# A change to a kernel

A Trainium2 kernel in raw Bass. Each change is traced through the code before it is run; then its result is given, and at the end why.

## The inputs

The reference program's inputs, by name, type and shape:

~~~text
L0_attn_x: float32 [2, 4096, 512]
L0_attn_Wq: float32 [512, 512]
L0_attn_Wk: float32 [512, 512]
L0_attn_Wv: float32 [512, 512]
L0_attn_Wa: float32 [512, 16]
L0_attn_ba: float32 [16]
L0_attn_Wb: float32 [512, 16]
L0_attn_bb: float32 [16]
L0_attn_Wg: float32 [512, 512]
L0_attn_Wo: float32 [512, 512]
L0_attn_g_norm: float32 [512]
L0_ffn_slot_init: float32 [64, 512]
L0_ffn_slot_scale: float32 [64, 1]
L0_ffn_w1: float32 [256, 1024]
L0_ffn_b1: float32 [256]
L0_ffn_w2: float32 [64, 256]
L0_ffn_b2: float32 [64]
L0_ffn_gru_wih: float32 [1536, 512]
L0_ffn_gru_whh: float32 [1536, 512]
L0_ffn_gru_bih: float32 [1536]
L0_ffn_gru_bhh: float32 [1536]
L0_ffn_wv: float32 [512, 512]
L0_ffn_bv: float32 [512]
L0_ffn_wo: float32 [512, 512]
L0_ffn_bo: float32 [512]
L0_ffn_tau: float32 [1]
~~~

## The kernel

This version passes the check below. Parts that the changes do not touch are left out, as marked.

~~~python
import numpy as np
import concourse.bass as bass
from concourse import mybir
from concourse.alu_op_type import AluOpType as ALU
from contextlib import ExitStack
f32 = mybir.dt.float32
i32 = mybir.dt.int32
ACT = mybir.ActivationFunctionType
AX = mybir.AxisListType
B, T, D = 2, 4096, 512
H, HD = 16, 32
NS, HID = 64, 256
P = 128
KC = D // P
NT = T // P
CH = 32
NC = P // CH
BIG = -3.0e38
def build(nc, x, Wq, Wk, Wv, Wa, ba, Wb, bb, Wg, Wo, g_norm, slot_init, slot_scale, w1, b1, w2, b2,
          wih, whh, bih, bhh, wv, bv, wo, bo, tau, out):
    ctx = ExitStack()
    with ctx:
        def sb(name, cols, dt=f32):
            return ctx.enter_context(nc.sbuf_tensor(name, [P, cols], dt))
        def sem(name):
            return ctx.enter_context(nc.semaphore(name))
        def sem2(name):
            return [sem(f"{name}{b}") for b in range(B)]
        x2_dram = nc.dram_tensor("x2_scratch", (B, NT, P, D), f32, kind="Internal").ap()
        at_dram = [nc.dram_tensor(f"alphaT_scratch{m}", (NT, P, P), f32, kind="Internal").ap() for m in range(2)]
        n_dram = nc.dram_tensor("n_scratch", (B, H, P, CH), f32, kind="Internal").ap()
        y_dram = nc.dram_tensor("y_scratch", (B, H, P, CH), f32, kind="Internal").ap()
        wih_dram = nc.dram_tensor("wihT_scratch", (P, 12 * D), f32, kind="Internal").ap()
        vo_dram = nc.dram_tensor("voT_scratch", (P, KC * D), f32, kind="Internal").ap()
# ... lines 35 to 37 left out
        w_ab = sb("w_ab", KC * 2 * H)
# ... lines 39 to 47 left out
        before = sb("before", P)
        upto = sb("upto", P)
        after = sb("after", P)
# ... lines 51 to 54 left out
        ab_bias = sb("ab_bias", 2 * H)
# ... lines 56 to 68 left out
        xnT = [sb(f"xnT{b}", D) for b in range(B)]
# ... lines 70 to 89 left out
        def heads(t, n=1):
            return t[:, 0:n * D].rearrange("p (h e) -> p h e", h=H)
        def bc(col):
            return col.unsqueeze(2).to_broadcast([P, H, HD])
        def allheads(mask):
            return mask.unsqueeze(1).to_broadcast([P, H, HD])
        SMALL = {}
        at = 0
# ... lines 98 to 104 left out
        def s(b, name):
            o, n = SMALL[name]
            return sm[b][:, o:o + n]
# ... lines 108 to 111 left out
        AB = [ctx.enter_context(nc.psum_tensor(f"AB{b}", [P, 1024], f32)) for b in range(B)]
        C = [ctx.enter_context(nc.psum_tensor(f"C{b}", [P, 512], f32)) for b in range(B)]
        ST = [ctx.enter_context(nc.psum_tensor(f"ST{b}", [P, 512], f32)) for b in range(B)]
        A = [AB[b][:, 0:512] for b in range(B)]
        Bk = [AB[b][:, 512:1024] for b in range(B)]
        ld = sem("ld")
        ring_in = [sem(f"ring_in{r}") for r in range(4)]
# ... lines 119 to 121 left out
        dve_own, pool_own, act_own = sem("dve_own"), sem("pool_own"), sem("act_own")
        xin_in, at_in, x2_st, at_st = sem2("xin_in"), sem("at_in"), sem2("x2_st"), sem("at_st")
        each = ("ffn_ps x1 bn xn xT_ps xnT k_ps v_ps ab_ps q_ps g_ps ssk kn v_ev qsq ssq q_ev "
                "zi gate e4 dec_ps draw d33 gram_ps s_ps scp y_ps yq "
                "y3 yT_ps yT x2 rbn rrs rxn rxT_ps rxnT h_ps hT lg_ps top ex al").split()
        shared = ("uw qg wo_ps ksq rs rk rq ez ln la be tanh rhsd cum_ps kd kqt kp qaT yv yrs ysq nn gq_ps "
                  "uw_ps kbd pt qe y1_ps xhold ghold rqh").split()
        S = {n: sem2(n) for n in each}
        S.update({n: [sem(n)] * B for n in shared})
        def both(i, b):
            return 2 * i - 1 + b
        sl_ps, sacc, aT_ps, aT = sem("sl_ps"), sem("sacc"), sem("aT_ps"), sem("aT")
        n_out, n_in, y_out, y_in = sem("n_out"), sem("n_in"), sem("y_out"), sem("y_in")
        eye_set, inv, wih_st, wih_in = sem("eye_set"), sem("inv"), sem("wih_st"), sem("wih_in")
# ... lines 136 to 138 left out
        def stand_alone(e):
            e.sem_inc(carriers, 1)
        class Own:
            def __init__(self, e, sm_):
                self.e, self.sem, self.base, self.n = e, sm_, 0, 0
            def __call__(self, ins):
                ins.then_inc(self.sem, 1)
                self.n += 1
                self.e.wait_ge(self.sem, self.base + self.n)
        jobs = []
        for j in range(2):
            jobs.append((w1[j * P:(j + 1) * P, 0:D], P, KC, ("w1", j)))
        jobs.append((w2, NS, 2, ("w2", 0)))
        for j in range(4):
            jobs.append((wo[j * P:(j + 1) * P, :], P, KC, ("wo", j)))
# ... lines 154 to 158 left out
        NJ = len(jobs)
        HSJ = [j for j in range(NJ) if jobs[j][3][0] == "hs"][0]
        rings = [kn[0], kn[1], qs[0], qs[1]]
        tps = [A[0], A[1], Bk[0], Bk[1]]
        woT = vk[0]
        hsT = gate[0]
        whh_ring = [gate[1], dr[0]]
        wih_region = [(kqT[0], 2), (kqT[1], 2), (qg[0], 2), (qg[1], 2), (bd[1], 4)]
        def wihT_at(k, j):
            n = 3 * k + j
            for buf, cols in wih_region:
                if n < cols:
                    return buf[:, n * D:(n + 1) * D]
                n -= cols
        def woT_at(k):
            return (vk[0], vk[1])[k // 2][:, (k % 2) * D:(k % 2 + 1) * D]
        def dest(j):
            kind, r = jobs[j][3]
            if kind == "w1":
                return w1T[:, :].rearrange("p (k n) -> p k n", k=KC)[:, :, r * P:(r + 1) * P]
            if kind == "w2":
                return w2T[:, :].rearrange("p (k n) -> p k n", k=2)
            if kind == "hs":
                return hsT[:, :].rearrange("p (k n) -> p k n", k=KC)
            if kind == "whh":
                return whh_ring[r % 2][:, :].rearrange("p (k n) -> p k n", k=KC)
            return None
        LD = 16 * 20
        b1c = ss[0]
        wvn = [pk[k // 2][:, (k % 2) * D:(k % 2 + 1) * D] for k in range(KC)]
        w1b = [nblk[:, 0:D], nblk[:, D:2 * D]]
        bhh_t, bih_t = (yblk, xnT[0]), (qa[1], xnT[1])
        bv_c, bo_t = ss[1], u[1]
        mean_t, prod_t = scr[0], scr[1]
        ssc = sm[0][:, 0:1]
        taut = sm[0][:, 1:2]
        def ring_user(j, n):
            seen = 0
            for jj in range(NJ):
                if jobs[jj][0] is not None:
                    if seen == n - 4:
                        return jj + 1
                    seen += 1
        def ring_no(j):
            return sum(1 for jj in range(j) if jobs[jj][0] is not None)
        def diagonal(b, c):
            return bd[b][CH * c:CH * (c + 1), :].rearrange("p (h m) -> p h m", h=H)[:, :, CH * c:CH * (c + 1)]
        def gh_part(pe, mm, r, j):
            pe.wait_ge(wt_ev, HSJ + 2 + r)
            if r >= 2:
                pe.wait_ge(gh_ev, r - 1)
            for k in range(KC):
                last = mm(C[r % 2][:, 0:P], hsT[:, k * P:(k + 1) * P], whh_ring[r % 2][:, k * P:(k + 1) * P],
                          start=(k == 0), stop=(k == KC - 1))
            last.then_inc(gh_ps, 1)
        giT, gr, gz, gn, ht, hTT = kn[0], qs[0], qs[1], gate[0], gate[1], kn[1]
        NMID = 4
        def mid(e, m):
            o_pe, o_act, o_dve = 4 * m, 5 * m, 7 * m
            if e is nc.tensor:
                mm, tr = nc.tensor.matmul, nc.tensor.transpose
                e.wait_ge(mid_dve, o_dve + 1)
                e.wait_ge(aT, NT * (m + 1))
                for k in range(KC):
                    last = tr(Bk[0][:, k * P:(k + 1) * P], ht[:, k * P:(k + 1) * P], ident[:, :])
                last.then_inc(mid_pe, 1)
                e.wait_ge(mid_act, o_act + 1)
                if m == 1:
                    e.wait_ge(wih_in, 16 * (len(wih_region) + 1))
                for j, dst in enumerate((A[0], A[1], C[0])):
                    for k in range(KC):
                        last = mm(dst[:, :], giT[:, k * P:(k + 1) * P], wihT_at(k, j),
                                  start=(k == 0), stop=(k == KC - 1))
                last.then_inc(mid_pe, 1)
                e.wait_ge(mid_dve, o_dve + 6)
                for k in range(KC):
                    last = tr(Bk[0][:, k * P:(k + 1) * P], ht[:, k * P:(k + 1) * P], ident[:, :])
                last.then_inc(mid_pe, 1)
                e.wait_ge(mid_act, o_act + 5)
                for k in range(KC):
                    last = mm(Bk[1][:, :], hTT[:, k * P:(k + 1) * P], voT[:, k * D:(k + 1) * D],
                              start=(k == 0), stop=(k == KC - 1))
                last.then_inc(mid_pe, 1)
                e.wait_ge(mid_dve, o_dve + 7)
            elif e is nc.scalar:
                act = nc.scalar.activation
                e.wait_ge(mid_pe, o_pe + 1)
                act(giT[:, :], Bk[0][:, :], ACT.Copy).then_inc(mid_act, 1)
                e.wait_ge(mid_dve, o_dve + 2)
                act(gr[:, :], gr[:, :], ACT.Sigmoid).then_inc(mid_act, 1)
                e.wait_ge(mid_dve, o_dve + 3)
                act(gz[:, :], gz[:, :], ACT.Sigmoid).then_inc(mid_act, 1)
                e.wait_ge(mid_dve, o_dve + 4)
                act(gn[:, :], gn[:, :], ACT.Tanh).then_inc(mid_act, 1)
                e.wait_ge(mid_pe, o_pe + 3)
                act(hTT[:, :], Bk[0][:, :], ACT.Copy).then_inc(mid_act, 1)
        @block.sync
        def _(sp):
            def load(dst, src):
                sp.dma_start(dst, src, allow_slow_non_contiguous=True).then_inc(ld, 16)
            load(hs[0:NS, :], slot_init)
            load(hs[NS:P, :], slot_init)
            load(ssc[0:NS, :], slot_scale)
            load(ssc[NS:P, :], slot_scale)
            load(taut, tau.partition_broadcast(P))
            load(b1c[:, 0:2], b1.rearrange("(j p) -> p j", p=P))
            load(b2s[:, :], b2.partition_broadcast(P))
            load(bv_c[:, 0:KC], bv.rearrange("(j p) -> p j", p=P))
            load(bo_t[:, :], bo.partition_broadcast(P))
            load(ab_bias[:, 0:H], ba.partition_broadcast(P))
            load(ab_bias[:, H:2 * H], bb.partition_broadcast(P))
            load(gcol[:, :], g_norm.rearrange("(j p) -> p j", p=P))
            load(bih_t[0][:, :], bih[0:2 * D].partition_broadcast(P))
# ... lines 272 to 290 left out
            for m, w in enumerate((Wk, Wv, Wq, Wg)):
                load(w4[:, :, m, :], w.rearrange("(k p) n -> p k n", p=P))
            wab = w_ab[:, :].rearrange("p (k m n) -> p k m n", k=KC, m=2)
            for m, w in enumerate((Wa, Wb)):
                load(wab[:, :, m, :], w.rearrange("(k p) n -> p k n", p=P))
            def load_x(src, n, i, free):
                for b in range(B):
                    if free is not None:
                        sp.wait_ge(free[b], i)
                    sp.dma_start(xin[b][:, :], src[b, bass.ds(n, 1), :, :].rearrange("o p d -> (o p) d"))\
                        .then_inc(xin_in[b], 16)
            def store_at(m, n, count):
                sp.wait_ge(aT, count)
                sp.dma_start(at_dram[m][bass.ds(n, 1), :, :].rearrange("o p d -> (o p) d"), aT_out[:, :])\
                    .then_inc(at_st, 16)
# ... lines 306 to 325 left out
            def load_at(m, n):
                sp.dma_start(aT_in[:, :], at_dram[m][bass.ds(n, 1), :, :].rearrange("o p d -> (o p) d"))\
                    .then_inc(at_in, 16)
            def prefetch(m):
                load_x(x_t, m, m, S["x1"])
                load_at(0, m)
# ... lines 332 to 385 left out
        def _(pe):
# ... lines 387 to 407 left out
            pe.wait_ge(gh_ev, 12)
            mm(C[0][:, :], aT_in[0:NS, :], hs[0:NS, :], start=True, stop=True).then_inc(set_pe, 1)
            for k in range(KC):
                if k >= 2:
# ... lines 412 to 419 left out
            def transpose_to(dst, src):
                for k in range(KC):
                    last = tr(dst[:, k * P:(k + 1) * P], src[:, k * P:(k + 1) * P], ident[:, :])
                return last
            def route_xT(j, n, dst, src, bs=range(B)):
                for b in bs:
                    pe.wait_ge(S["rxn"][b], n)
                    if j is not None:
                        pe.wait_ge(S["yT"][b], j)
                    transpose_to(dst[b], src[b]).then_inc(S["rxT_ps"][b], 1)
            def route_hidden(j, n, dst, bs=range(B)):
                for b in bs:
                    pe.wait_ge(S["rxnT"][b], n)
                    if j is not None:
                        pe.wait_ge(S["x2"][b], j)
                    for j2 in range(2):
                        for k in range(KC):
                            last = mm(dst[b][:, j2 * P:(j2 + 1) * P], w1T[:, k * HID + j2 * P:k * HID + (j2 + 1) * P],
                                      xnT[b][:, k * P:(k + 1) * P], start=(k == 0), stop=(k == KC - 1))
                    last.then_inc(S["h_ps"][b], 1)
            def route_logits(j, n):
                for b in range(B):
                    if j is None and b == 0:
                        pe.wait_ge(aT, n - 1)
                    pe.wait_ge(S["hT"][b], n)
                    for j2 in range(2):
                        last = mm(Bk[b][:, HID:HID + NS], hT[b][:, j2 * P:(j2 + 1) * P], w2T[:, j2 * NS:(j2 + 1) * NS],
                                  start=(j2 == 0), stop=(j2 == 1))
                    last.then_inc(S["lg_ps"][b], 1)
            def route_slots(j, n, src):
                if j is None:
                    pe.wait_ge(sacc, n - 1)
                for b in range(B):
                    pe.wait_ge(S["al"][b], n)
                    al = alpha[:, b * NS:(b + 1) * NS]
                    mm(A[0][b * NS:(b + 1) * NS, :], al, src[b][:, :], start=True, stop=True)
                    last = mm(A[1][b * NS:(b + 1) * NS, 0:1], al, ones[:, 0:1], start=True, stop=True)
                last.then_inc(sl_ps, 1)
                tr(Bk[0][:, 3 * P:4 * P], alpha[:, :], ident[:, :]).then_inc(aT_ps, 1)
            def pass1_pe(n, odd, more):
                route_logits(None, n)
                if more:
                    route_xT(None, n + 1, C, rx[1 - odd])
                    route_hidden(None, n + 1, ST)
                route_slots(None, n, rx[odd])
# ... lines 465 to 467 left out
            with pe.Fori(1, NT // 2) as i:
                pass1_pe(2 * i - 1, 1, True)
                pass1_pe(2 * i, 0, True)
            pass1_pe(NT - 1, 1, True)
            pass1_pe(NT, 0, False)
            mid(pe, 0)
            def h32(t, c, h, w, o, n):
                return t[CH * c:CH * (c + 1), h * w + o:h * w + o + n]
            def blocks(b, rhs):
                for h in range(H):
                    last = mm(AB[b][:, h * 2 * HD:(h + 1) * 2 * HD], bd[b][:, h * P:(h + 1) * P],
                              rhs[:, h * 2 * HD:(h + 1) * 2 * HD], start=True, stop=True)
                return last
            def project(b, m, dst):
                for k in range(KC):
                    last = mm(dst, xnT[b][:, k * P:(k + 1) * P], w_kvqg[:, (k * 4 + m) * D:(k * 4 + m + 1) * D],
                              start=(k == 0), stop=(k == KC - 1))
                return last
            def first_ffn(m, free, count):
                for b in range(B):
                    if free is not None:
                        pe.wait_ge(S[free][b], count)
                    pe.wait_ge(at_in, 16 * m)
                    mm(C[b][:, :], aT_in[b * NS:(b + 1) * NS, :], sv[b * NS:(b + 1) * NS, :], start=True, stop=True)\
                        .then_inc(S["ffn_ps"][b], 1)
            def first_xT(m):
                for b in range(B):
                    pe.wait_ge(S["xn"][b], m)
                    transpose_to(C[b], xn[b]).then_inc(S["xT_ps"][b], 1)
            def first_k(m):
                for b in range(B):
                    pe.wait_ge(S["xnT"][b], m)
                    project(b, 0, C[b][:, :]).then_inc(S["k_ps"][b], 1)
            def project_q(b, n):
                pe.wait_ge(S["kn"][b], n)
                project(b, 2, C[b][:, :]).then_inc(S["q_ps"][b], 1)
            def project_v(b, n):
                pe.wait_ge(S["q_ev"][b], n)
                project(b, 1, C[b][:, :]).then_inc(S["v_ps"][b], 1)
            def update(b, j):
                pe.wait_ge(S["scp"][b], NC * (j - 1) + 1)
                stand_alone(pe)
                for c in range(NC):
                    o = CH * ((c + 1) % NC)
                    for h in range(H):
                        mm(ST[b][o:o + CH, h * HD:(h + 1) * HD], h32(pk[b], c, h, 2 * HD, HD, HD),
                           h32(u[b], c, h, HD, 0, HD), start=(h == 0), stop=False, skip_group_check=True)
            def step_pe(n, j, m):
                if n is not None:
                    if j is not None:
                        pe.wait_ge(sacc, j + NT - 1)
                    for b in range(B):
                        for k in range(KC):
                            last = mm(A[b][:, 0:2 * H], xnT[b][:, k * P:(k + 1) * P], w_ab[:, k * 2 * H:(k + 1) * 2 * H],
                                      start=(k == 0), stop=(k == KC - 1))
                        last.then_inc(S["ab_ps"][b], 1)
                    project_q(0, n)
                    if j is not None:
                        pe.wait_ge(aT, j + NT - 1)
                    for b in range(B):
                        pe.wait_ge(S["la"][b], both(n, b))
                        for m2, mask in enumerate((before, upto, after, chunk)):
                            last = mm(A[b][:, 64 + m2 * H:64 + (m2 + 1) * H], mask[:, :], s(b, "la"), start=True, stop=True)
                        last.then_inc(S["cum_ps"][b], 1)
                    for b in range(B):
                        pe.wait_ge(S["rhsd"][b], both(n, b))
                        mm(Bk[b][:, :], after[:, :], dr[b][:, :], start=True, stop=True).then_inc(S["dec_ps"][b], 1)
                    project_q(1, n)
                if j is not None:
                    pe.wait_ge(aT, j + NT - 1)
                    pe.wait_ge(y_in, 16 * B * NC * j)
                    for b in range(B):
                        pe.wait_ge(S["kp"][b], both(j, b))
                        if n is not None:
                            pe.wait_ge(S["e4"][b], n)
                            pe.wait_ge(S["draw"][b], n)
                        else:
                            pe.wait_ge(sacc, j + NT - 1)
                        blocks(b, vk[b]).then_inc(S["uw_ps"][b], 1)
                if n is not None:
                    project_v(0, n)
                if j is not None:
                    for b in range(B):
                        pe.wait_ge(S["uw"][b], both(j, b))
                        pe.wait_ge(S["kd"][b], both(j, b))
                        blocks(b, pk[b]).then_inc(S["gq_ps"][b], 1)
                for b in range(B):
                    if n is not None:
                        pe.wait_ge(S["kbd"][b], both(n, b))
                        if j is not None:
                            pe.wait_ge(S["qg"][b], both(j, b))
                        else:
                            pe.wait_ge(S["e4"][b], n)
                            pe.wait_ge(S["draw"][b], n)
                        blocks(b, kqT[b]).then_inc(S["gram_ps"][b], 1)
                if j is not None:
                    update(0, j)
                    update(1, j)
                if n is not None:
                    project_v(1, n)
                for b in range(B):
                    if j is not None:
# ... lines 570 to 572 left out
                        for h in range(H):
                            for c in range(NC):
                                last = mm(h32(C[b], c, h, HD, 0, HD), h32(pk[b], c, h, 2 * HD, 0, CH),
                                          h32(u[b], c, h, HD, 0, HD), start=(h == 0), stop=False, skip_group_check=True)
                        last.then_inc(S["y1_ps"][b], 1)
                def project_g(first, last):
                    if n is None:
                        return
                    for q in range(first, last):
                        b, k = q // KC, q % KC
                        if k == 0:
                            pe.wait_ge(S["pt"][b], both(n, b))
                        ins = mm(Bk[b][:, :], xnT[b][:, k * P:(k + 1) * P], w_kvqg[:, (k * 4 + 3) * D:(k * 4 + 4) * D],
                                 start=(k == 0), stop=(k == KC - 1))
                        if k == KC - 1:
                            ins.then_inc(S["g_ps"][b], 1)
                G_UPTO = (0, 3, 6, 8, 8)
                for c in range(NC):
                    if j is not None:
                        for b in range(B):
# ... lines 593 to 597 left out
                            for h in range(H):
                                last = mm(ST[b][o:o + CH, h * HD:(h + 1) * HD], h32(qg[b], c, h, 2 * HD, HD, HD),
                                          h32(ss[b], c, h, HD, 0, HD), start=False, stop=True, skip_group_check=True)
                            last.then_inc(S["s_ps"][b], 1)
                            for h in range(H):
                                last = mm(h32(C[b], c, h, HD, 0, HD), h32(qg[b], c, h, 2 * HD, 0, CH),
                                          h32(ss[b], c, h, HD, 0, HD), start=False, stop=True, skip_group_check=True)
                            if c == NC - 1:
                                last.then_inc(S["y_ps"][b], 1)
# ... lines 607 to 612 left out
                if j is not None:
# ... lines 614 to 618 left out
                    for b in range(B):
# ... lines 620 to 622 left out
                        for k in range(KC):
                            last = mm(Bk[b][:, :], xnT[b][:, k * P:(k + 1) * P], w_out[:, k * D:(k + 1) * D],
                                      start=(k == 0), stop=(k == KC - 1))
                        last.then_inc(S["wo_ps"][b], 1)
# ... lines 627 to 645 left out
            with pe.Fori(NT + 1, 2 * NT + 1) as i:
                for b in range(B):
                    pe.wait_ge(at_in, 16 * i)
                    pe.wait_ge(S["x1"][b], i - 1)
                    mm(C[b][:, :], aT_in[b * NS:(b + 1) * NS, :], sv[b * NS:(b + 1) * NS, :], start=True, stop=True)\
                        .then_inc(S["ffn_ps"][b], 1)
        @block.scalar
        def _(sc):
            act = nc.scalar.activation
            own = Own(sc, act_own)
            for j in range(0, NJ):
# ... lines 657 to 661 left out
                if kind in ("wo", "wih"):
                    for k in range(KC):
                        to = woT_at(k)[:, r * P:(r + 1) * P] if kind == "wo" else wihT_at(k, r // 4)[:, r % 4 * P:(r % 4 + 1) * P]
                        last = act(to, view[:, k, :], ACT.Copy)
                    last.then_inc(wt_ev, 1)
                else:
                    act(dest(j), view, ACT.Copy).then_inc(wt_ev, 1)
            def move(dst, src, n, ps, done):
                sc.wait_ge(ps, n)
                act(dst, src, ACT.Copy).then_inc(done, 1)
            def route_move_x(n, src, bs=range(B)):
                for b in bs:
                    move(xnT[b][:, :], src[b][:, :], n, S["rxT_ps"][b], S["rxnT"][b])
            def route_gelu(n, src):
                for b in range(B):
                    sc.wait_ge(S["h_ps"][b], n)
                    for j in range(2):
                        last = act(hT[b][:, j * P:(j + 1) * P], src[b][:, j * P:(j + 1) * P], ACT.Gelu, bias=h_bias[:, j:j + 1])
                    last.then_inc(S["hT"][b], 1)
            def route_exp(n):
                for b in range(B):
                    sc.wait_ge(S["top"][b], n)
                    act(lgt[b][:, 2 * NS:3 * NS], lgt[b][:, 0:NS], ACT.Exp, bias=s(b, "negm")).then_inc(S["ex"][b], 1)
            def route_aT(n):
                sc.wait_ge(aT_ps, n)
                sc.wait_ge(at_st, 16 * (n - 1))
                act(aT_out[:, :], Bk[0][:, 3 * P:4 * P], ACT.Copy).then_inc(aT, 1)
            sc.wait_ge(ready, 1)
            route_move_x(1, C)
            route_gelu(1, ST)
            with sc.Fori(1, NT) as i:
                route_move_x(i + 1, C)
                route_exp(i)
                route_gelu(i + 1, ST)
                route_aT(i)
            route_exp(NT)
            route_aT(NT)
            mid(sc, 0)
            def move_first(m):
                for b in range(B):
                    move(xnT[b][:, :], C[b][:, :], m, S["xT_ps"][b], S["xnT"][b])
            def square_k(m):
                for b in range(B):
                    sc.wait_ge(S["k_ps"][b], m)
                    act(scr[b][:, :], C[b][:, :], ACT.Square).then_inc(S["ksq"][b], 1)
            def move_state(j, b, c):
                sc.wait_ge(S["s_ps"][b], NC * (j - 1) + c)
                act(ss[b][CH * c:CH * (c + 1), :], ST[b][CH * c:CH * (c + 1), :], ACT.Copy).then_inc(S["scp"][b], 1)
            def step_act(n, j, m):
                if j is not None:
                    for b in range(B):
                        move_state(j, b, 0)
                if n is not None:
                    for b in range(B):
                        sc.wait_ge(S["zi"][b], n)
                        act(s(b, "ez"), s(b, "zi"), ACT.Exp).then_inc(S["ez"][b], 1)
                    for b in range(B):
                        sc.wait_ge(S["ez"][b], both(n, b))
                        act(s(b, "ln"), s(b, "ez")[:, 0:H], ACT.Ln, bias=1.0).then_inc(S["ln"][b], 1)
                    def move_q(b):
                        sc.wait_ge(S["q_ps"][b], n)
                        act(qs[b][:, :], C[b][:, :], ACT.Copy)
                        sc.wait_ge(S["ssk"][b], n)
                        act(scr[b][:, :], C[b][:, :], ACT.Square).then_inc(S["q_ev"][b], 1)
                    move_q(0)
                    for b in range(B):
                        sc.wait_ge(S["cum_ps"][b], both(n, b))
                        act(s(b, "e4"), A[b][:, 64:64 + 4 * H], ACT.Exp).then_inc(S["e4"][b], 1)
                    for b in range(B):
                        sc.wait_ge(S["dec_ps"][b], n)
                        act(dr[b][:, :], Bk[b][:, :], ACT.Exp).then_inc(S["draw"][b], 1)
                    move_q(1)
                def move_v(b):
                    if n is None:
                        return
                    if j is not None:
                        sc.wait_ge(S["uw_ps"][b], both(j, b))
                    move(heads(vk[b], 2)[:, :, 0:HD], C[b][:, :].rearrange("p (h e) -> p h e", h=H), n,
                         S["v_ps"][b], S["v_ev"][b])
                if j is not None:
                    for b in range(B):
                        sc.wait_ge(S["uw_ps"][b], both(j, b))
                        for c in range(NC):
                            act(diagonal(b, c), heads(AB[b], 2)[CH * c:CH * (c + 1), :, HD:2 * HD], ACT.Copy)
                        act(heads(u[b]), heads(AB[b], 2)[:, :, 0:HD], ACT.Copy).then_inc(S["uw"][b], 1)
                move_v(0)
                if n is not None:
                    for b in range(B):
                        sc.wait_ge(S["kqt"][b], both(n, b))
                        if j is not None:
                            sc.wait_ge(S["gq_ps"][b], both(j, b))
                        for c in range(NC):
                            last = act(diagonal(b, c), heads(kqT[b], 2)[CH * c:CH * (c + 1), :, 0:HD], ACT.Copy)
                        last.then_inc(S["kbd"][b], 1)
                move_v(1)
                def tanh_g(b):
                    if n is not None:
                        sc.wait_ge(S["g_ps"][b], n)
                        sc.wait_ge(S["qe"][b], both(n, b))
                        act(scr[b][:, :], Bk[b][:, :], ACT.Tanh, scale=0.5).then_inc(S["tanh"][b], 1)
                for c in range(1, NC):
                    if j is not None:
                        for b in range(B):
                            move_state(j, b, c)
                    if c >= NC - B:
                        tanh_g(c - (NC - B))
                if j is not None:
                    for b in range(B):
                        sc.wait_ge(S["yq"][b], j)
                        act(u[b][:, :], kn[b][:, :], ACT.Square, accum_out=s(b, "ys")).then_inc(S["ysq"][b], 1)
                    for b in range(B):
                        move(xnT[b][:, :], A[b][:, :], j, S["yT_ps"][b], S["yT"][b])
                    for b in range(B):
                        sc.wait_ge(S["x2"][b], j)
                        sc.dma_start(x2_dram[b, bass.ds(j - 1, 1), :, :].rearrange("o p d -> (o p) d"), xh[b][:, :])\
                            .then_inc(x2_st[b], 16)
                        route_move_x(j + NT, A, (b,))
                    route_gelu(j + NT, Bk)
                if m is not None:
                    move_first(m)
# ... lines 782 to 797 left out
        def _(pl):
# ... lines 799 to 805 left out
            def power(dst, a, n):
                return g.tensor_tensor(dst, a, half[:, 0:n], ALU.pow)
            def rstd(b, n, bn, rs):
                pl.wait_ge(S[bn][b], n)
                stand_alone(pl)
                own(g.tensor_scalar(s(b, "vs"), s(b, "mv")[:, 1:2], 1e-5, None, ALU.add))
                power(s(b, "rstd"), s(b, "vs"), 1).then_inc(S[rs][b], 1)
            pl.wait_ge(ready, 1)
# ... lines 814 to 819 left out
            def hold(dst, src):
                return g.tensor_copy(dst, src)
            def step_pool(n, j, m):
                if n is not None:
                    for b in range(B):
                        pl.wait_ge(S["la"][b], both(n, b))
                        g.tensor_tensor(heads(dr[b]), bc(s(b, "la")), allheads(tri[:, :]), ALU.mult).then_inc(S["rhsd"][b], 1)
                    for b in range(B):
                        pl.wait_ge(S["ssq"][b], n)
# ... lines 829 to 841 left out
                    for b in range(B):
                        if j is not None:
                            pl.wait_ge(S["qg"][b], both(j, b))
                        pl.wait_ge(S["e4"][b], n)
                        g.tensor_tensor(heads(qa[b], 2)[:, :, HD:2 * HD], bc(s(b, "e4")[:, 3 * H:4 * H]),
                                        allheads(eye32[:, :]), ALU.mult).then_inc(S["qaT"][b], 1)
# ... lines 848 to 883 left out
            def over_k(m):
                for b in range(B):
                    pl.wait_ge(S["ssk"][b], m)
                    power(s(b, "rk"), s(b, "ssk"), H).then_inc(S["rk"][b], 1)
# ... lines 888 to 891 left out
            PER = 1 + 2 * 4
# ... lines 893 to 901 left out
        def _(ve):
# ... lines 903 to 963 left out
            def moments(b, src, bn):
                own(v.bn_stats(s(b, "stats"), src))
                stand_alone(ve)
                v.bn_aggr(s(b, "mv"), s(b, "stats")).then_inc(bn, 1)
            def route_moments(n, src, b):
                if src is xin:
                    ve.wait_ge(xin_in[b], 16 * n)
                else:
                    ve.wait_ge(S["x2"][b], n - NT)
                stand_alone(ve)
                moments(b, src[b][:, :], S["rbn"][b])
            def route_normalise(n, src, dst, b):
                ve.wait_ge(S["rrs"][b], n)
                ts(dst[b][:, :], src[b][:, :], s(b, "mv")[:, 0:1], s(b, "rstd"), ALU.subtract, ALU.mult)\
                    .then_inc(S["rxn"][b], 1)
            def route_top(n):
                for b in range(B):
                    lg, rep = lgt[b][:, 0:NS], lgt[b][:, NS:2 * NS]
                    ve.wait_ge(S["lg_ps"][b], n)
                    own(stt(lg, Bk[b][:, HID:HID + NS], itau[:, :], b2s[:, :], ALU.mult, ALU.add))
                    stand_alone(ve)
                    own(v.max(s(b, "top"), lg))
                    ts(s(b, "negm"), s(b, "top")[:, 0:1], -1.0, None, ALU.mult).then_inc(S["top"][b], 1)
                    stand_alone(ve)
                    own(v.match_replace(out=rep, in_to_replace=s(b, "top"), in_values=lg, imm_value=BIG))
                    own(tt(rep, lg, rep, ALU.not_equal))
            def route_weights(n):
                for b in range(B):
                    e, al = lgt[b][:, 2 * NS:3 * NS], alpha[:, b * NS:(b + 1) * NS]
                    ve.wait_ge(S["ex"][b], n)
                    own(tt(lgt[b][:, 0:NS], e, lgt[b][:, NS:2 * NS], ALU.mult))
                    own(v.tensor_reduce(s(b, "den"), lgt[b][:, 0:NS], AX.X, ALU.add))
                    own(v.reciprocal(s(b, "rden"), s(b, "den")))
                    ve.wait_ge(aT_ps, n - 1)
                    ts(al, lgt[b][:, 0:NS], s(b, "rden"), None, ALU.mult).then_inc(S["al"][b], 1)
            def route_sums(n):
                ve.wait_ge(sl_ps, n)
                tt(slotacc[:, 0:D], slotacc[:, 0:D], A[0][:, :], ALU.add)
                tt(slotacc[:, D:D + 1], slotacc[:, D:D + 1], A[1][:, 0:1], ALU.add).then_inc(sacc, 1)
            def pass1_dve(n, odd, more):
                route_top(n)
                if more:
                    for b in range(B):
                        route_moments(n + 2, xin, b)
                route_weights(n)
                route_sums(n)
                if more:
                    for b in range(B):
                        route_normalise(n + 2, xin, rx[odd], b)
            ROUTE = 2 * (1 + 1 + 1 + 1 + 1 + 3)
# ... lines 1014 to 1020 left out
            with ve.Fori(1, NT // 2) as i:
                own.base, own.n = base0 + 2 * ROUTE * (i - 1), 0
                pass1_dve(2 * i - 1, 1, True)
                pass1_dve(2 * i, 0, True)
                assert own.n == 2 * ROUTE
            own.base, own.n = 0, base0 + 2 * ROUTE * (NT // 2 - 1)
            pass1_dve(NT - 1, 1, False)
            pass1_dve(NT, 0, False)
            def mid_dve_part(m):
                o_pe, o_act = 4 * m, 5 * m
                ve.wait_ge(sacc, NT * (m + 1))
                own(ts(s(0, "den"), slotacc[:, D:D + 1], 1e-8, None, ALU.add))
                own(v.reciprocal(s(0, "rden"), s(0, "den")))
                own(ts(ht[:, :], slotacc[:, 0:D], s(0, "rden"), None, ALU.mult))
                own(v.memset(slotacc[:, :], 0.0))
                ve.nop().then_inc(mid_dve, 1)
                ve.wait_ge(mid_pe, o_pe + 2)
                tt(gr[:, :], A[0][:, :], gh[:, 0:D], ALU.add).then_inc(mid_dve, 1)
                tt(gz[:, :], A[1][:, :], gh[:, D:2 * D], ALU.add).then_inc(mid_dve, 1)
                own(tt(gn[:, :], C[0][:, :], bih_n[:, :], ALU.add))
                ve.wait_ge(mid_act, o_act + 2)
                own(tt(gr[:, :], gr[:, :], gh[:, 2 * D:3 * D], ALU.mult))
                tt(gn[:, :], gn[:, :], gr[:, :], ALU.add).then_inc(mid_dve, 1)
                ve.wait_ge(mid_act, o_act + 4)
                own(tt(gr[:, :], hs[:, :], gn[:, :], ALU.subtract))
                own(tt(gz[:, :], gz[:, :], gr[:, :], ALU.mult))
                own(tt(ht[:, :], gn[:, :], gz[:, :], ALU.add))
                ve.nop().then_inc(mid_dve, 2)
                ve.wait_ge(mid_pe, o_pe + 4)
                stt(sv[:, :], Bk[1][:, :], 0.5, bvo[:, :], ALU.mult, ALU.add).then_inc(mid_dve, 1)
            mid_dve_part(0)
            def first_x1(m, held):
                for b in range(B):
                    ve.wait_ge(S["ffn_ps"][b], m)
                    ve.wait_ge(xin_in[b], 16 * (m + NT))
                    if held:
                        ve.wait_ge(S["xhold"][b], both(m - 1, b))
                    tt(xc[b][:, :], xin[b][:, :], C[b][:, :], ALU.add).then_inc(S["x1"][b], 1)
                    ve.wait_ge(S["x1"][b], m)
                    moments(b, xc[b][:, :], S["bn"][b])
                for b in range(B):
                    ve.wait_ge(S["rs"][b], both(m, b))
                    ts(xn[b][:, :], xc[b][:, :], s(b, "mv")[:, 0:1], s(b, "rstd"), ALU.subtract, ALU.mult)\
                        .then_inc(S["xn"][b], 1)
            def invert(n, first, last):
                if n is None:
                    return
                if first == 0:
                    ve.wait_ge(eye_set, n)
                    ve.wait_ge(n_in, 16 * n)
                N = nblk[:, :].rearrange("p (s t) -> p s t", s=CH)
                Y = yblk[:, :].rearrange("p (r t) -> p r t", r=CH)
                for s_ in range(first, last):
                    rows, cols = s_ + 1, CH - 1 - s_
                    o = outer[:, 0:rows * cols].rearrange("p (r t) -> p r t", r=rows)
                    own(tt(o, Y[:, 0:rows, s_:s_ + 1].to_broadcast([P, rows, cols]),
                           N[:, s_:s_ + 1, s_ + 1:CH].to_broadcast([P, rows, cols]), ALU.mult))
                    ins = tt(Y[:, 0:rows, s_ + 1:CH], Y[:, 0:rows, s_ + 1:CH], o, ALU.subtract)
                    if s_ < CH - 2:
                        own(ins)
                    else:
                        ins.then_inc(inv, 1)
            def square_sums(m, b):
                ve.wait_ge(S["ksq"][b], both(m, b))
                own(v.tensor_reduce(s(b, "ssk"), heads(scr[b]), AX.X, ALU.add))
                ts(s(b, "ssk"), s(b, "ssk"), 1e-24, None, ALU.max).then_inc(S["ssk"][b], 1)
            def first_k(m):
                for b in range(B):
                    ve.wait_ge(S["rk"][b], both(m, b))
                    tt(heads(kn[b]), C[b][:, :].rearrange("p (h e) -> p h e", h=H), bc(s(b, "rk")), ALU.mult)\
                        .then_inc(S["kn"][b], 1)
                for b in range(B):
                    ve.wait_ge(S["kn"][b], m)
                    v.transpose(heads(kqT[b], 2)[:, :, 0:HD], heads(kn[b]))
            def step_dve(n, j, m):
                if n is not None:
                    for b in range(B):
                        ve.wait_ge(S["ab_ps"][b], n)
                        own(tt(s(b, "ab"), A[b][:, 0:2 * H], ab_bias[:, :], ALU.add))
                        za, zb = s(b, "ab")[:, 0:H], s(b, "ab")[:, H:2 * H]
                        stt(s(b, "zi")[:, 0:H], za, -1.0, za, ALU.mult, ALU.min)
                        ts(s(b, "zi")[:, H:2 * H], zb, -1.0, 80.0, ALU.mult, ALU.min).then_inc(S["zi"][b], 1)
                    for b in range(B):
                        ve.wait_ge(S["ln"][b], both(n, b))
                        stt(s(b, "la"), s(b, "ab")[:, 0:H], 0.0, s(b, "ln"), ALU.min, ALU.subtract).then_inc(S["la"][b], 1)
                        own(ts(s(b, "opb"), s(b, "ez")[:, H:2 * H], 1.0, None, ALU.add))
                        v.reciprocal(s(b, "be"), s(b, "opb")).then_inc(S["be"][b], 1)
                if n is not None:
                    for b in range(B):
                        ve.wait_ge(S["q_ev"][b], n)
                        own(v.tensor_reduce(s(b, "ssq"), heads(scr[b]), AX.X, ALU.add))
                        ts(s(b, "ssq"), s(b, "ssq"), 1e-24, None, ALU.max).then_inc(S["ssq"][b], 1)
                        v.transpose(heads(kqT[b], 2)[:, :, HD:2 * HD], heads(qs[b])).then_inc(S["kqt"][b], 1)
                if j is not None:
                    for b in range(B):
                        ve.wait_ge(S["gq_ps"][b], both(j, b))
                        ve.wait_ge(S["qaT"][b], both(j, b))
                        tt(qg[b][:, :], qa[b][:, :], AB[b][:, :], ALU.subtract).then_inc(S["qg"][b], 1)
                if n is not None:
                    for b in range(B):
                        ve.wait_ge(S["e4"][b], n)
                        if j is not None:
                            ve.wait_ge(S["uw_ps"][b], both(j, b))
                        tt(heads(vk[b], 2)[:, :, HD:2 * HD], heads(kn[b]), bc(s(b, "e4")[:, 0:H]), ALU.mult)\
                            .then_inc(S["kp"][b], 1)
                    for b in range(B):
                        if j is not None:
                            ve.wait_ge(S["qg"][b], both(j, b))
                        own(tt(heads(scr[b]), heads(qs[b]), bc(s(b, "e4")[:, H:2 * H]), ALU.mult))
                        v.transpose(heads(qa[b], 2)[:, :, 0:HD], heads(scr[b])).then_inc(S["qe"][b], 1)
                    for b in range(B):
                        ve.wait_ge(S["gram_ps"][b], n)
                        ve.wait_ge(S["d33"][b], n)
                        tt(heads(nn[b]), AB[b][:, :].rearrange("p (h e) -> p h e", h=H)[:, :, 0:HD],
                           D33[b][:, :, 0:HD], ALU.mult).then_inc(S["nn"][b], 1)
                invert(n, 0, 8)
                if n is not None:
                    for b in range(B):
# ... lines 1139 to 1143 left out
                for b in range(B):
                    if n is not None:
                        ve.wait_ge(S["tanh"][b], both(n, b))
                        if j is not None:
                            ve.wait_ge(S["ghold"][b], both(n - 1, b))
                        stt(gate[b][:, :], scr[b][:, :], 1.0, Bk[b][:, :], ALU.add, ALU.mult).then_inc(S["gate"][b], 1)
                    if b == 0:
                        invert(n, 15, 18)
                if j is not None:
# ... lines 1153 to 1159 left out
                    for b in range(B):
                        ve.wait_ge(S["ysq"][b], both(j, b))
                        ts(s(b, "yv"), s(b, "ys"), 1.0 / D, 1e-5, ALU.mult, ALU.add).then_inc(S["yv"][b], 1)
                    for b in range(B):
                        ve.wait_ge(S["yrs"][b], both(j, b))
# ... lines 1165 to 1167 left out
                if j is not None:
                    for b in range(B):
                        ve.wait_ge(S["wo_ps"][b], both(j, b))
                        ve.wait_ge(S["xhold"][b], both(j, b))
                        tt(xh[b][:, :], xh[b][:, :], Bk[b][:, :], ALU.add).then_inc(S["x2"][b], 1)
                        route_moments(j + NT, xh, b)
                        route_normalise(j + NT, xh, qs, b)
                if m is not None:
                    first_x1(m, True)
                if j is not None:
                    route_top(j + NT)
# ... lines 1179 to 1199 left out
            PER = ROUTE + 2 * 6 + 2 * (CH - 1) - 1
# ... lines 1201 to 1209 left out
            with ve.Fori(NT + 1, 2 * NT + 1) as i:
                for b in range(B):
                    ve.wait_ge(S["ffn_ps"][b], i)
                    ve.wait_ge(xin_in[b], 16 * (i + NT))
                    ve.wait_ge(x2_st[b], 16 * (i - 1))
                    tt(xc[b][:, :], xin[b][:, :], C[b][:, :], ALU.add).then_inc(S["x1"][b], 1)
_INS = ['L0_attn_x', 'L0_attn_Wq', 'L0_attn_Wk', 'L0_attn_Wv', 'L0_attn_Wa', 'L0_attn_ba', 'L0_attn_Wb', 'L0_attn_bb',
        'L0_attn_Wg', 'L0_attn_Wo', 'L0_attn_g_norm', 'L0_ffn_slot_init', 'L0_ffn_slot_scale', 'L0_ffn_w1', 'L0_ffn_b1',
        'L0_ffn_w2', 'L0_ffn_b2', 'L0_ffn_gru_wih', 'L0_ffn_gru_whh', 'L0_ffn_gru_bih', 'L0_ffn_gru_bhh', 'L0_ffn_wv',
        'L0_ffn_bv', 'L0_ffn_wo', 'L0_ffn_bo', 'L0_ffn_tau']
_OUTS = [((B, T, D), 'float32')]
def kernel(**inputs):
# ... lines 1222 to 1227 left out
    for name in _INS:
        a = _np.ascontiguousarray(inputs[name])
        arrays[f"in_{name}_dram"] = a
        args.append(nc.dram_tensor(f"in_{name}_dram", a.shape, _mybir.dt.from_np(a.dtype), kind="ExternalInput").ap())
    for i, (shape, dtype) in enumerate(_OUTS):
        dt = _mybir.dt.from_np(_np.dtype(dtype))
        args.append(nc.dram_tensor(f"out_{i}_dram", shape, dt, kind="ExternalOutput").ap())
# ... lines 1235 to 1239 left out
~~~

## The check

Each version is built for the chip and then run in the instruction-level simulator with its race detector on. The run must end, and the outputs must be finite and agree with the reference within bounds. A version can fail by a data race, a semaphore race, a deadlock, NaN or inf, wrong values, a read of memory that it has not written, or a refusal by the build. The simulator fills memory that was never written with NaN and refuses most reads of bytes that still belong to an earlier tile. The race detector takes semaphore waits and drains, with what follows from them, as order. Queue order serves between TensorE's matmuls and transposes, except in the row-tile case below; on another engine it does not order a compute instruction's write after an earlier compute instruction's read, whatever the distance. It also counts as data races, when nothing orders them, two engines on one PSUM bank and 32-partition quadrant, reads included; two matmuls from different row tiles of one tiling mode into one bank and quadrant; and two Pool instructions in which different Q7 cores both read or both write the same 16 partitions, the cores being counted from each operand's start partition. A wait on an engine's compute instruction covers its earlier compute instructions. Most reads of SBUF or PSUM bytes last written under another tensor's name are refused, padding included.

## Change 1, to the kernel above

~~~diff
--- before.py
+++ after.py
@@ -201,6 +201,9 @@
                     seen += 1
         def ring_no(j):
             return sum(1 for jj in range(j) if jobs[jj][0] is not None)
+        def ab_place(b):
+            at = HID + NS + b * 2 * H
+            return Bk[1][:, at:at + 2 * H]
         def diagonal(b, c):
             return bd[b][CH * c:CH * (c + 1), :].rearrange("p (h m) -> p h m", h=H)[:, :, CH * c:CH * (c + 1)]
         def gh_part(pe, mm, r, j):
@@ -514,20 +517,19 @@
                            h32(u[b], c, h, HD, 0, HD), start=(h == 0), stop=False, skip_group_check=True)
             def step_pe(n, j, m):
                 if n is not None:
-                    if j is not None:
-                        pe.wait_ge(sacc, j + NT - 1)
                     for b in range(B):
                         for k in range(KC):
-                            last = mm(A[b][:, 0:2 * H], xnT[b][:, k * P:(k + 1) * P], w_ab[:, k * 2 * H:(k + 1) * 2 * H],
+                            last = mm(ab_place(b), xnT[b][:, k * P:(k + 1) * P], w_ab[:, k * 2 * H:(k + 1) * 2 * H],
                                       start=(k == 0), stop=(k == KC - 1))
                         last.then_inc(S["ab_ps"][b], 1)
                     project_q(0, n)
                     if j is not None:
+                        pe.wait_ge(sacc, j + NT - 1)
                         pe.wait_ge(aT, j + NT - 1)
                     for b in range(B):
                         pe.wait_ge(S["la"][b], both(n, b))
                         for m2, mask in enumerate((before, upto, after, chunk)):
-                            last = mm(A[b][:, 64 + m2 * H:64 + (m2 + 1) * H], mask[:, :], s(b, "la"), start=True, stop=True)
+                            last = mm(A[b][:, m2 * H:(m2 + 1) * H], mask[:, :], s(b, "la"), start=True, stop=True)
                         last.then_inc(S["cum_ps"][b], 1)
                     for b in range(B):
                         pe.wait_ge(S["rhsd"][b], both(n, b))
@@ -726,7 +728,7 @@
                     move_q(0)
                     for b in range(B):
                         sc.wait_ge(S["cum_ps"][b], both(n, b))
-                        act(s(b, "e4"), A[b][:, 64:64 + 4 * H], ACT.Exp).then_inc(S["e4"][b], 1)
+                        act(s(b, "e4"), A[b][:, 0:4 * H], ACT.Exp).then_inc(S["e4"][b], 1)
                     for b in range(B):
                         sc.wait_ge(S["dec_ps"][b], n)
                         act(dr[b][:, :], Bk[b][:, :], ACT.Exp).then_inc(S["draw"][b], 1)
@@ -1096,7 +1098,8 @@
                 if n is not None:
                     for b in range(B):
                         ve.wait_ge(S["ab_ps"][b], n)
-                        own(tt(s(b, "ab"), A[b][:, 0:2 * H], ab_bias[:, :], ALU.add))
+                    for b in range(B):
+                        own(tt(s(b, "ab"), ab_place(b), ab_bias[:, :], ALU.add))
                         za, zb = s(b, "ab")[:, 0:H], s(b, "ab")[:, H:2 * H]
                         stt(s(b, "zi")[:, 0:H], za, -1.0, za, ALU.mult, ALU.min)
                         ts(s(b, "zi")[:, H:2 * H], zb, -1.0, 80.0, ALU.mult, ALU.min).then_inc(S["zi"][b], 1)
~~~

### Trace

1. The hunks in order.
 - Hunk 1 adds `ab_place(b)`, a view of PSUM `Bk[1]` at columns `HID + NS + b*2*H`.
 - Hunk 2 (`step_pe`) sends the `w_ab` matmuls there instead of to `A[b][:, 0:32]`. It moves the `sacc` wait from before these matmuls to after `project_q(0, n)`. It also moves the cumulative results from `A[b]` columns 64.. to columns 0...
 - Hunk 3 (`step_act`) reads `A[b][:, 0:4 * H]` for `e4`.
 - Hunk 4 (`step_dve`) waits on `ab_ps` for both b first, then reads `ab_place(b)` for each b.

2. Shapes. HID=256, NS=64, H=16, so `at` is 320 for b=0 and 352 for b=1, each 32 columns wide. The union is 320:384 of a 512-column bank. The logits of b=1 use `Bk[1][:, 256:320]` and the hidden values use 0:256. The alpha transpose uses `Bk[0][:, 384:512]`, in another bank. The two places do not overlap and stay inside bank 1 of `AB[1]`. The inner `at` is local to the function, so the outer `at` is not disturbed. The DVE operand is fp32, and the `tt` has one PSUM input and one SBUF input (`ab_bias`), which is legal. The output of each matmul is 128 partitions by 32 columns, also legal.

3. Do the two groups in one bank harm each other? The b=0 group runs k=0..3 with `start` on k=0 and finishes before b=1 starts. The `start=True` of b=1 clears the bank's written bits but not its data (the Trainium skill, PSUM page). Nothing later adds onto the b=0 columns, so 320:352 keeps its finished sum. The bits would matter only to an open group. The hidden, logit and output groups of the previous step were all stopped.

4. Bank sharing between PE and DVE inside the pair: can DVE read b=0 while PE writes b=1 in the same bank? The old loop waited and read per b. The new one runs `ve.wait_ge(S["ab_ps"][b], n)` for b=0 and b=1, and only then issues `own(tt(s(b, "ab"), ab_place(b), ...))`. The `ab_ps[1]` increment sits on the last matmul of b=1, so every write to the bank is complete before the first read.

5. Next PE write into `Bk[1]` after that. PE issues `project_q(0, n)` into `C[0]`, the cumulative products into `A[b]`, then `mm(Bk[b], after, dr[b])`. For b=1 that is `Bk[1]`, behind `S["rhsd"][1] >= both(n, 1)`. Pool posts it after `la[1]`, and DVE posts `la[1]` after both `own(tt(... ab_place ...))` calls have been waited for. ACT touches `Bk[1]` only after `dec_ps[1]`. The b=0 `dec` matmul uses `Bk[0]`, which DVE no longer reads in this stretch. The read window closes on `la`.

6. Who used `Bk[1]` before the new writes, now that `sacc` is not waited for first? First trip, n=1, j=None: the last user is `mid`, where PE writes `Bk[1]` and DVE reads it in `stt(sv, Bk[1], ...)`. `mid` on PE ends with `e.wait_ge(mid_dve, o_dve + 7)`. DVE gives 1+1+1+1+2+1 = 7, with the seventh on that `stt`. The read is over.

7. A middle trip, taking j=5 and n=6. Routing of j=4 used index 68. ACT read `Bk[1][:, 0:256]` in `route_gelu`, and `route_logits` waited for `hT[1] >= 68` on PE. DVE read `Bk[1][:, 256:320]` in `route_top`, under `own`. `route_weights` follows on DVE and posts `al[1]`, and `route_slots` waits for `al[1] >= 68` on PE.
   Was `route_slots` for j=4 issued on PE before this step? Its call is in left-out lines of `step_pe`. However, the old line `pe.wait_ge(sacc, j + NT - 1)` at the head of the step asks for sacc 36, the sum of tile 4. DVE posts that only after `sl_ps` 36, which comes from `route_slots` on the same in-order PE stream. Were the call later, the passing kernel would stand still. So PE has already waited for `al[1]`, and with it for the last DVE read of `Bk[1]`. `al` precedes `sacc`, and the new ab writes need only `al`.

8. What does `route_sums` read, and might it collide with anything before the delayed `sacc` wait? It reads `A[0]` and `A[1][:, 0:1]`. Before the wait PE now writes only `Bk[1]` and `C[0]`, which are other banks. ACT's `route_aT` may still be reading `Bk[0][:, 384:512]`, again another bank. The b=0 ab result was placed in `Bk[1]`, so it does not meet that read.

9. `project_q(0, n)` also comes ahead of the `sacc` wait now. It writes `C[0]`, whose readers were ACT's `square_k` and DVE's `first_k` multiply. `pe.wait_ge(S["kn"][0], n)` follows that multiply. The multiply waited for `rk`, which needs `ssk`, which needs `ksq`. The `sacc` wait contributed nothing here.

10. `A[b]` for the cumulative products. Both `sacc` and `aT` are waited for before the first `mm(A[b][:, m2 * H:...])`. The `sacc` increment is on the second `tt` of `route_sums`, and a wait on it covers the first one. For j=None, `A[0]` and `A[1]` were read by DVE in `mid`, before mid_dve 7. Columns are 0:16, 16:32, 32:48 and 48:64. ACT reads 0:64 after `cum_ps[b]`, in the same order before/upto/after/chunk, so `e4` keeps its slices. While ACT reads `A[0]`, PE may write `A[1]`, a different bank. The next PE writes to AB are `blocks`, which wait for `e4` and `draw` of that b.

11. Does DVE lose an order it had through `ab_ps`? The wait formerly implied its own `sacc` increments. After `route_sums`, the next `slotacc` access is the next step's sum, reached through many `own` waits, or `mid_dve_part`, which first waits for `sacc`. The first DVE instruction in the new step writes `s(b,"ab")`. Its earlier readers (`zi`, `la`) lie a whole step back, before many `own` waits. The tt is itself under `own`, and since that wait covers earlier instructions, it clears everything queued before it.

12. Deadlock: PE needs `kn[0]` before `sacc` now. Both depend on DVE work whose PE inputs were issued in the previous step, or for n=1 in the lead-in. DVE waits for both `ab_ps`, and PE produces both without a wait between them. There is no cycle.

13. Counts. `own` is still called once per b for the ab add, so `PER` and its base stay correct. `ab_ps`, `zi` and `la` each increment once per b and step. The shared `la` semaphore still goes b=0 then b=1, matching `both(n, b)`. For the last step, n=None, the moved wait is skipped exactly as before.

14. Parts of `step_pe`, `step_act`, `step_dve`, `step_pool` and `step_sp` are left out. No printed line outside the diff reads the old ab or cumulative columns.

15. Weighing: the riskiest new access is the ab matmul into `Bk[1]` with no `sacc` wait ahead of it, beside DVE's logit read of the same bank. It is closed by `pe.wait_ge(S["al"][b], n)` in `route_slots`. The second is the DVE read of b=0 beside the b=1 write, closed by the split wait loop. No fault stands on the printed lines, so the forecast is a pass.

Verdict before the run: it passes the check (chance of passing: 92 in 100).

### Result

The version passed the check.

## Why change 1 passed

A near version failed with a data race:

~~~text
PsumBankConflict: PSUM bank conflict (core 0): DVE READ(AB1) and the earlier PE WRITE(AB1) both use PSUM bank 3, partitions 0-31, and nothing orders them: the earlier instruction is PE instruction #1301 and engine DVE is only synchronized with PE instructions through #1297.
Prior Instruction I-919 :  PE Matmult out=[dt.float32@AB1_set+864:[[1024, 128], [1, 32]]] in=[dt.float32@w_ab_set+96:[[128, 128], [1, 32]], dt.float32@xnT1_set+384:[[512, 128], [1, 128]]] start_tensor_calc=False stop_tensor_calc=True tile_size=(128, 128) tile_position=(0, 0)  update:S[ab_ps1]++1
[cut]
~~~

From that version to this one:

~~~diff
--- before.py
+++ after.py
@@ -1099,4 +1099,5 @@
                     for b in range(B):
                         ve.wait_ge(S["ab_ps"][b], n)
+                    for b in range(B):
                         own(tt(s(b, "ab"), ab_place(b), ab_bias[:, :], ALU.add))
                         za, zb = s(b, "ab")[:, 0:H], s(b, "ab")[:, H:2 * H]
~~~

The risky point is that both gate groups now sit in one PSUM bank. `ab_place(0)` is `Bk[1]` columns 320:352 and `ab_place(1)` is 352:384. PE fills the first, then the second, with no wait between them. DVE must therefore not read the first while PE still writes the second.

The order comes from a separate loop. `ve.wait_ge(S["ab_ps"][b], n)` runs for both b before any `own(tt(s(b, "ab"), ab_place(b), ...))`. The increment of `ab_ps1` sits on the last matmul of b=1.

The near version lacked the second `for b in range(B):`, so DVE read after the wait for b=0 alone. Its message names a DVE read of AB1 against the PE write at `AB1_set+864`, which is 512 + 352, in bank 3. DVE was synchronized only through #1297, four matmuls before #1301, which fits the last b=0 matmul (KC is 4).

The rule is in the check and the message, and the Trainium skill's PSUM page states it for the chip: two engines must not touch one bank and quadrant together, even at disjoint columns. In the passing kernel the groups lay in `A[0]` and `A[1]`, separate banks, so a wait per b was enough.

The trace in hindsight. The forecast was right. Step 4 decided it, and the near version's message confirms the danger it names.

Step 7 is false where it says "Routing of j=4 used index 68", and again in its waits for 68. NT is 32, so the index is 36, as the same step's sacc 36 shows.

Step 10 is false in "The next PE writes to AB are `blocks`". The `dec_ps` matmuls into `Bk[b]` come first, in another bank than `A[b]`.

No step traced n=2, j=1, where the last printed users before the new write are the `tanh` and `gate` reads of `Bk[1]`. The `xn` wait in `first_xT` orders them, provided that PE calls it for that tile before the step; the call is in left-out lines.

Step 7 inferred an unprinted `route_slots` call. The pass settles the moved `sacc` wait for the simulator only.

To carry over. When results that had a PSUM bank each are packed into one bank and quadrant, check that the reader on another engine waits for the last write to the whole bank, not only for the columns it reads, unless that write itself waits for the reader.
